# A change to a kernel

A Trainium2 kernel in Tile for eight cores. Each change is traced through the code before it is run; then its result is given, and at the end why.

## The inputs

From the reference program:

~~~python
kernel_name = 'mk_xattn_ffn_d2_seqx_r4_5add20'
~~~

The reference program's inputs, by name, type and shape, before any split over the cores:

~~~text
x: bfloat16 [4, 512, 256]
ctx_1024: bfloat16 [4, 512, 256]
L0_xattn_W_diff: bfloat16 [256, 256]
L0_xattn_b_diff: bfloat16 [256]
L0_xattn_ln_g: bfloat16 [256]
L0_xattn_ln_b: bfloat16 [256]
L0_xattn_W1: bfloat16 [1024, 256]
L0_xattn_b1: bfloat16 [1024]
L0_xattn_W2: bfloat16 [256, 1024]
L0_xattn_b2: bfloat16 [256]
L0_ffn_W_in: bfloat16 [256, 256]
L0_ffn_b_in: bfloat16 [256]
L0_ffn_W_gate: bfloat16 [256, 8]
L0_ffn_b_gate: bfloat16 [8]
L0_ffn_W1: bfloat16 [8, 256, 1024]
L0_ffn_b1: bfloat16 [8, 1024]
L0_ffn_W2: bfloat16 [8, 1024, 256]
L0_ffn_b2: bfloat16 [8, 256]
L0_ffn_W_out: bfloat16 [256, 256]
L0_ffn_b_out: bfloat16 [256]
L1_xattn_Wq: bfloat16 [256, 256]
L1_xattn_bq: bfloat16 [256]
L1_xattn_Wk: bfloat16 [256, 256]
L1_xattn_bk: bfloat16 [256]
L1_xattn_Wv: bfloat16 [256, 256]
L1_xattn_bv: bfloat16 [256]
L1_xattn_Wo: bfloat16 [256, 256]
L1_xattn_bo: bfloat16 [256]
L1_ffn_w_red: bfloat16 [256, 16]
L1_ffn_wg: bfloat16 [8, 16]
L1_ffn_W1: bfloat16 [8, 256, 512]
L1_ffn_b1: bfloat16 [8, 512]
L1_ffn_W2: bfloat16 [8, 512, 256]
L1_ffn_b2: bfloat16 [8, 256]
~~~

## The kernel

This version passes the check below. Parts that the changes do not touch are left out, as marked.

~~~python
import contextlib
import concourse.bass as bass
import concourse.tile as tile
from concourse import mybir
from concourse.masks import make_identity
ACT = mybir.ActivationFunctionType
OP = mybir.AluOpType
AX = mybir.AxisListType
F32 = mybir.dt.float32
F16 = mybir.dt.float16
BF = mybir.dt.bfloat16
P = 128
S_LIM = 75.0
def input_shard_spec():
    b = (("core_a", "core_b"), None, None)
    return {"x": b, "ctx_1024": b}
def kernel(tc, ins, outs):
    nc = tc.nc
    with (
        tc.tile_pool(name="wt", bufs=1) as wt,
        tc.tile_pool(name="act", bufs=1) as sb,
        tc.tile_pool(name="work", bufs=2) as wk,
        tc.tile_pool(name="tp", bufs=2, space=bass.MemoryType.PSUM) as tpp,
    ):
        body(nc, tc, ins, outs, wt, sb, wk, tpp)
def body(nc, tc, ins, outs, wt, sb, wk, tpp):
    pe, dve, act, pool, sp = nc.tensor, nc.vector, nc.scalar, nc.gpsimd, nc.sync
    pools = contextlib.ExitStack()
    psp = pools.enter_context(tc.tile_pool(name="ps", bufs=4, space=bass.MemoryType.PSUM))
    ppp = pools.enter_context(tc.tile_pool(name="pp", bufs=2, space=bass.MemoryType.PSUM))
    def pp_():
        return ppp.tile([P, 512], F32, tag="pp", name="pp")
    def ps():
        return psp.tile([P, 512], F32, tag="ps", name="ps")
    def tp(dt=F16):
        return tpp.tile([P, 1024], dt, tag="tp", name="tp")
    idf = wt.tile([P, P], F32, name="idf")
    make_identity(nc, idf[:])
    ones = wt.tile([1, 512], F16, name="ones")
    pool.memset(ones[:], 1.0)
    half = wt.tile([P, 1], F32, name="half")
    pool.memset(half[:], 0.5)
    warm = wt.tile([P, 1], F32, name="warm")
    act.activation(out=warm[:], in_=half[:], func=ACT.Tanh)
    mhalf = wt.tile([P, 8], F32, name="mhalf")
    pool.memset(mhalf[:], -0.5)
    blk = wt.tile([P, P], BF, name="blk")
    pool.memset(blk[:], 0.0)
    hsel = wt.tile([P, 64], BF, name="hsel")
    pool.memset(hsel[:], 0.0)
    for j in range(4):
        pool.memset(blk[32 * j:32 * j + 32, 32 * j:32 * j + 32], 1.0)
        pool.memset(hsel[32 * j:32 * j + 32, j::20], 1.0)
    pid = sp.partition_id()
    odd = pid % 2
    own = odd * 256
    oth = (1 - odd) * 256
    xf = ins["x"].rearrange("b n d -> (b n) d")
    cf = ins["ctx_1024"].rearrange("b n d -> (b n) d")
    xt = sb.tile([P, 4, 256], BF, name="xt")
    ct = sb.tile([P, 4, 256], BF, name="ct")
    for src, dst in ((xf, xt), (cf, ct)):
        sp.dma_start(out=dst[:, 0:2, :], in_=src[bass.ds(own, 256), :].rearrange("(i p) d -> p i d", p=P))
        sp.dma_start(out=dst[:, 2:4, :], in_=src[bass.ds(oth, 256), :].rearrange("(i p) d -> p i d", p=P))
    def load_w(name, k, n, eng=sp, tag=None):
        t = wt.tile([P, k, n], BF, tag=tag or "w_" + name, name="w_" + name)
        eng.dma_start(out=t[:], in_=ins[name].rearrange("(k p) n -> p k n", p=P))
        return t
    row = {}
    def load_row(n, eng):
        t = wt.tile([1, 256], BF, name="row_" + n)
        eng.dma_start(out=t[:], in_=ins[n].rearrange("(o n) -> o n", o=1))
        row[n] = t[:]
    col_off = {}
    def load_cols(t, n, cnt, r, eng):
        src = ins[n]
        if len(src.shape) == 2:
            src = src.rearrange("e h -> (e h)")
        eng.dma_start(out=t[r:r + cnt, :], in_=src.rearrange("(k p) -> k p", p=P))
        col_off[n] = r
    rowsA = wt.tile([16, 128], BF, name="rowsA")
    rowsB = wt.tile([96, 128], BF, name="rowsB")
    load_row("L0_xattn_b_diff", act)
    load_row("L0_xattn_ln_g", act)
    load_row("L0_xattn_ln_b", act)
    load_cols(rowsA, "L0_xattn_b1", 8, 0, act)
    load_cols(rowsA, "L0_xattn_ln_g", 2, 8, pool)
    load_cols(rowsA, "L0_xattn_ln_b", 2, 10, pool)
    load_cols(rowsA, "L0_ffn_b_in", 2, 12, pool)
    load_row("L0_xattn_b2", pool)
    load_row("L1_xattn_bk", pool)
    load_row("L1_xattn_bv", pool)
    load_row("L1_xattn_bq", pool)
    def load_wT(name, k, n, src=None, dst=None):
        t = dst if dst is not None else wt.tile([P, k, n], BF, name="wT_" + name)[:]
        sp.dma_start_transpose(out=t, in_=ins[name][:, :] if src is None else src)
        return t
    wdT = load_wT("L0_xattn_W_diff", 2, 256)
    ctT = sb.tile([P, 2, 512], BF, name="ctT")
    load_wT("ctx0", 2, 256, cf[bass.ds(own, 256), :], ctT[:, :, 0:256])
    load_wT("ctx1", 2, 256, cf[bass.ds(oth, 256), :], ctT[:, :, 256:512])
    wx1T = load_wT("L0_xattn_W1", 2, 1024)
    wx2T = load_wT("L0_xattn_W2", 8, 256)
    winT = load_wT("L0_ffn_W_in", 2, 256)
    win = load_w("L0_ffn_W_in", 2, 256)
    wk_ = load_w("L1_xattn_Wk", 2, 256)
    wv_ = load_w("L1_xattn_Wv", 2, 256)
    wq_ = load_w("L1_xattn_Wq", 2, 256)
    def load_small(n, shape, src, eng=sp):
        t = wt.tile(shape, BF, name="s_" + n)
        eng.dma_start(out=t[:], in_=src)
        return t
    wgate = load_small("wgate", [P, 2, 8], ins["L0_ffn_W_gate"].rearrange("(k p) n -> p k n", p=P))
    bgate = load_small("bgate", [1, 8], ins["L0_ffn_b_gate"].rearrange("(o n) -> o n", o=1))
    load_cols(rowsB, "L0_ffn_b1", 64, 0, sp)
    load_cols(rowsB, "L1_ffn_b1", 32, 64, sp)
    mw1, mw2 = [], []
    for e in range(8):
        a = wt.tile([P, 2, 1024], BF, tag=f"mw1_{e}", name=f"mw1_{e}")
        sp.dma_start(out=a[:], in_=ins["L0_ffn_W1"][e].rearrange("(k p) n -> p k n", p=P))
        b = wt.tile([P, 8, 256], BF, tag=f"mw2_{e}", name=f"mw2_{e}")
        sp.dma_start(out=b[:], in_=ins["L0_ffn_W2"][e].rearrange("(k p) n -> p k n", p=P))
        mw1.append(a)
        mw2.append(b)
        if e == 0:
# ... lines 126 to 128 left out
            nb2 = load_small("nb2", [8, 256], ins["L1_ffn_b2"][:, :])
            load_row("L0_ffn_b_out", sp)
            load_row("L1_xattn_bo", sp)
            wout = load_w("L0_ffn_W_out", 2, 256)
            wo_ = load_w("L1_xattn_Wo", 2, 256)
    id16 = wt.tile([P, P], F16, name="id16")
    dve.tensor_copy(out=id16[:], in_=idf[:])
    idb = wt.tile([P, P], BF, name="idb")
    dve.tensor_copy(out=idb[:], in_=idf[:])
    def rsqrt(out, in_, n):
        pool.tensor_tensor(out=out, in0=in_, in1=mhalf[0:in_.shape[0], 0:n], op=OP.pow)
    def ln_stats(src, n, tag):
        st = wk.tile([P, n, 6], F32, tag="st" + tag, name="st")
        mv = wk.tile([P, n, 2], F32, tag="mv" + tag, name="mv")
        ve = wk.tile([P, n], F32, tag="ve" + tag, name="ve")
        rs = wk.tile([P, n], F32, tag="rs" + tag, name="rs")
        for i in range(n):
            dve.bn_stats(out=st[:, i, :], in_=src[:, i, :])
            dve.bn_aggr(out=mv[:, i, :], in_=st[:, i, :])
            dve.tensor_scalar(out=ve[:, i:i + 1], in0=mv[:, i, 1:2], scalar1=1e-5, scalar2=None, op0=OP.add)
            rsqrt(rs[:, i:i + 1], ve[:, i:i + 1], 1)
        return mv, rs
    LCLIP = -18.420680743952367
    CL = 256e-8
    TT = sb.tile([P, 2, 4, 256], F32, tag="T1", name="TT")
    TK, TQ = TT[:, 0], TT[:, 1]
    LL = sb.tile([P, 2, 4, 256], F32, tag="L8", name="LL")
    LK, LQ = LL[:, 0], LL[:, 1]
    sums = wk.tile([P, 8], F32, name="sums")
    S = wk.tile([P, 8], F32, name="S")
    lnS = wk.tile([P, 8], F32, name="lnS")
    lim = wk.tile([P, 8], F32, name="lim")
    shf = wk.tile([P, 4], F32, name="shf")
    rinv = wk.tile([P, 8], F32, name="rinv")
    ab = wk.tile([P, 2, 8], F32, name="ab")
    nmr = wk.tile([P, 4], F32, name="nmr")
    lr = sb.tile([P, 4, 256], F16, tag="lr", name="lr")
    diff = sb.tile([P, 2, 256], F16, name="diff")
    mv, rs = ln_stats(xt, 4, "q")
# ... lines 168 to 173 left out
        dve.reduce_sum(out=sums[:, 4:8], in_=TK[:], axis=AX.X)
# ... lines 175 to 181 left out
    for i in range(4):
        dve.tensor_scalar(out=LK[:, i, :], in0=LK[:, i, :], scalar1=lim[:, 4 + i:5 + i], scalar2=shf[:, i:i + 1], op0=OP.max, op1=OP.add)
        dve.scalar_tensor_tensor(out=lr[:, i, :], in0=LQ[:, i, :], scalar=lim[:, i:i + 1], in1=LK[:, i, :], op0=OP.max, op1=OP.subtract)
    dve.reciprocal(out=rinv[:], in_=S[:])
    for j, c in enumerate((0.499 * 256, 0.5 * 256)):
        dve.tensor_scalar(out=ab[:, j, :], in0=rinv[:], scalar1=c, scalar2=None, op0=OP.mult)
    for i in range(2):
        kp = wk.tile([P, 256], F32, name="kp")
        qp = wk.tile([P, 256], F32, name="qp")
        dve.tensor_scalar(out=kp[:], in0=TK[:, i, :], scalar1=ab[:, 0, 4 + i:5 + i], scalar2=ab[:, 1, 4 + i:5 + i], op0=OP.mult, op1=OP.add)
        dve.tensor_scalar(out=kp[:], in0=kp[:], scalar1=CL, scalar2=None, op0=OP.max)
        dve.tensor_scalar(out=qp[:], in0=TQ[:, i, :], scalar1=ab[:, 0, i:i + 1], scalar2=ab[:, 1, i:i + 1], op0=OP.mult, op1=OP.add)
        dve.scalar_tensor_tensor(out=diff[:, i, :], in0=qp[:], scalar=CL, in1=kp[:], op0=OP.max, op1=OP.subtract)
    lrT = sb.tile([P, 2, 512], F16, tag="lrT", name="lrT")
    t = tp()
    for i in range(4):
        for d in range(2):
            pe.transpose(out=t[:, d * 512 + i * P:d * 512 + (i + 1) * P], in_=lr[:, i, d * P:(d + 1) * P], identity=id16[:])
    for d in range(2):
        dve.tensor_copy(out=lrT[:, d, :], in_=t[:, d * 512:(d + 1) * 512])
    diffT = sb.tile([P, 2, 256], F16, name="diffT")
# ... lines 203 to 206 left out
    act.copy(out=diffT[:].rearrange("p a b -> p (a b)"), in_=t[:, 0:512])
    e0 = sb.tile([P, 2, 512], F16, tag="lr", name="e0")
    rsum = wk.tile([P, 2], F32, name="rsum")
    mn = wk.tile([P, 2], F32, name="mn")
    nri = wk.tile([P, 2], F32, name="nri")
    SC = 1.0 / (16.0 * 256.0)
# ... lines 213 to 219 left out
    dve.reciprocal(out=nri[:], in_=rsum[:])
# ... lines 221 to 225 left out
    eT = sb.tile([P, 4, 256], F16, tag="lrT", name="eT")
    eTf = eT[:].rearrange("p a b -> p (a b)")
    dve.tensor_copy(out=eTf[:, 0:512], in_=t[:, 0:512])
    act.copy(out=eTf[:, 512:1024], in_=t[:, 512:1024])
    vW = sb.tile([P, 4, 256], F16, name="vW")
    base = sb.tile([P, 2, 256], F32, tag="rb", name="base")
    qown = sb.tile([P, 2, 256], F32, tag="ra", name="qown")
    for i in range(2):
        dve.tensor_scalar(out=qown[:, i, :], in0=xt[:, i, :], scalar1=mv[:, i, 0:1], scalar2=rs[:, i:i + 1], op0=OP.subtract, op1=OP.mult)
    for i in range(4):
        p = pp_()
        for d in range(2):
            pe.matmul(out=p[:, 0:256], lhsT=ctT[:, d, i * P:(i + 1) * P], rhs=wdT[:, d, :], start=(d == 0), stop=(d == 1))
        dve.tensor_copy(out=vW[:, i, :], in_=p[:, 0:256])
        if i < 2:
            dve.tensor_tensor(out=base[:, i, :], in0=p[:, 0:256], in1=qown[:, i, :], op=OP.add)
    bc = sb.tile([P, 3, 256], F32, name="bc")
    for j, n in enumerate(("L0_xattn_b_diff", "L0_xattn_ln_g", "L0_xattn_ln_b")):
        p = pp_()
        pe.matmul(out=p[:, 0:256], lhsT=ones[:, 0:P], rhs=row[n], start=True, stop=True)
        dve.tensor_copy(out=bc[:, j, :], in_=p[:, 0:256])
    xb = sb.tile([P, 2, 256], F32, name="xb")
    for i in range(2):
        pool.tensor_tensor(out=base[:, i, :], in0=base[:, i, :], in1=bc[:, 0, :], op=OP.add)
        pool.tensor_tensor(out=xb[:, i, :], in0=xt[:, i, :], in1=bc[:, 2, :], op=OP.add)
    cols = {}
    for nmx_, rws, cnt in (("A", rowsA, 14), ("B", rowsB, 96)):
        cc_ = wt.tile([P, cnt], F32, name="cols" + nmx_)
        t = tp(BF)
        pe.transpose(out=t[:, 0:cnt], in_=rws[0:cnt, :], identity=idb[0:cnt, 0:cnt])
        dve.tensor_copy(out=cc_[:], in_=t[:, 0:cnt])
        cols[nmx_] = cc_
    def col(n, j):
        o = col_off[n] + j
        return cols["B" if n in ("L0_ffn_b1", "L1_ffn_b1") else "A"][:, o:o + 1]
    binb = wt.tile([P, 2], BF, name="binb")
    dve.tensor_copy(out=binb[:], in_=cols["A"][:, 12:14])
    f = sb.tile([P, 2, 256], F32, tag="rc", name="f")
    for i in range(2):
# ... lines 265 to 267 left out
        dve.scalar_tensor_tensor(out=f[:, i, :], in0=p[:, 0:256], scalar=nri[:, i:i + 1], in1=base[:, i, :], op0=OP.mult, op1=OP.add)
    def transpose_tok(src16, evac):
        t = tp()
        for d in range(2):
            for i in range(2):
                pe.transpose(out=t[:, d * 256 + i * P:d * 256 + (i + 1) * P], in_=src16[:, i, d * P:(d + 1) * P], identity=id16[:])
        evac(t)
    def normed(src, mv, rs, out):
        for i in range(2):
            dve.tensor_scalar(out=out[:, i, :], in0=src[:, i, :], scalar1=mv[:, i, 0:1], scalar2=rs[:, i:i + 1], op0=OP.subtract, op1=OP.mult)
    def hilo(src, shape, nm):
        hi = wt.tile(shape, F16, name=nm + "hi")
        lo = wt.tile(shape, F16, name=nm + "lo")
        dve.tensor_copy(out=hi[:], in_=src)
        dve.tensor_tensor(out=lo[:], in0=src, in1=hi[:], op=OP.subtract)
        return hi, lo
# ... lines 284 to 287 left out
    wc0 = wt.tile([P, 2, 16], F16, name="wc0")
    pv = p[:, 0:16].rearrange("p (d e) -> p d e", d=2)
    dve.tensor_copy(out=wc0[:, :, 0:8], in_=pv)
    dve.tensor_tensor(out=wc0[:, :, 8:16], in0=pv, in1=wc0[:, :, 0:8], op=OP.subtract)
    p = pp_()
    for k in range(2):
        pe.matmul(out=p[0:1, 0:8], lhsT=binb[:, k:k + 1], rhs=wgate[:, k, :], start=(k == 0), stop=(k == 1))
    bg = wt.tile([1, 8], F32, name="bg")
    dve.tensor_tensor(out=bg[:], in0=p[0:1, 0:8], in1=bgate[:], op=OP.add)
    bgr = wt.tile([1, 16], F16, name="bgr")
    dve.tensor_copy(out=bgr[:, 0:8], in_=bg[:])
    dve.tensor_tensor(out=bgr[:, 8:16], in0=bg[:], in1=bgr[:, 0:8], op=OP.subtract)
    mv, rs = ln_stats(f, 2, "f")
    hn = sb.tile([P, 2, 256], F16, name="hn")
    normed(f, mv, rs, hn)
    hT = sb.tile([P, 2, 256], F16, name="hT")
    def ev(t):
        for d in range(2):
            dve.tensor_scalar(out=hT[:, d, :], in0=t[:, d * 256:(d + 1) * 256], scalar1=col("L0_xattn_ln_g", d), scalar2=col("L0_xattn_ln_b", d), op0=OP.mult, op1=OP.add)
    transpose_tok(hn, ev)
    mid = sb.tile([P, 8, 256], F16, tag="T1", name="mid")
    for k2 in range(4):
        p = ps()
        for kk in range(2):
            k = k2 * 2 + kk
            for d in range(2):
                pe.matmul(out=p[:, kk * 256:(kk + 1) * 256], lhsT=wx1T[:, d, k * P:(k + 1) * P], rhs=hT[:, d, :], start=(d == 0), stop=(d == 1))
        for kk in range(2):
            k = k2 * 2 + kk
            act.activation(out=mid[:, k, :], in_=p[:, kk * 256:(kk + 1) * 256], func=ACT.Gelu, bias=col("L0_xattn_b1", k))
    o = sb.tile([P, 2, 256], F32, tag="ra", name="o")
    for i in range(2):
        p = ps()
        pe.matmul(out=p[:, 0:256], lhsT=ones[:, 0:P], rhs=row["L0_xattn_b2"], start=True, stop=False)
        for k in range(8):
            pe.matmul(out=p[:, 0:256], lhsT=mid[:, k, i * P:(i + 1) * P], rhs=wx2T[:, k, :], start=False, stop=(k == 7))
        dve.tensor_tensor(out=o[:, i, :], in0=p[:, 0:256], in1=f[:, i, :], op=OP.add)
    mv, rs = ln_stats(o, 2, "o")
    x1 = sb.tile([P, 2, 256], F32, tag="rb", name="x1")
    for i in range(2):
        dve.scalar_tensor_tensor(out=o[:, i, :], in0=o[:, i, :], scalar=mv[:, i, 0:1], in1=bc[:, 1, :], op0=OP.subtract, op1=OP.mult)
        dve.scalar_tensor_tensor(out=x1[:, i, :], in0=o[:, i, :], scalar=rs[:, i:i + 1], in1=xb[:, i, :], op0=OP.mult, op1=OP.add)
    def router(xsrc, wc, bias, nm):
        mv, rs = ln_stats(xsrc, 2, nm)
        xc = wk.tile([P, 2, 256], F32, tag="xn", bufs=1, name="xc")
        hi = wk.tile([P, 2, 256], F16, tag="xhi", bufs=1, name="xhi")
        lo = wk.tile([P, 2, 256], F16, tag="xlo", bufs=1, name="xlo")
        for i in range(2):
            dve.tensor_scalar(out=hi[:, i, :], in0=xsrc[:, i, :], scalar1=mv[:, i, 0:1], scalar2=rs[:, i:i + 1], op0=OP.subtract, op1=OP.mult)
        for i in range(2):
            dve.tensor_scalar(out=xc[:, i, :], in0=xsrc[:, i, :], scalar1=mv[:, i, 0:1], scalar2=None, op0=OP.subtract)
            dve.scalar_tensor_tensor(out=lo[:, i, :], in0=xc[:, i, :], scalar=rs[:, i:i + 1], in1=hi[:, i, :], op0=OP.mult, op1=OP.subtract)
        hiT = sb.tile([P, 2, 256], F16, name=nm + "hiT")
        loT = sb.tile([P, 2, 256], F16, name=nm + "loT")
        transpose_tok(hi, lambda t: dve.tensor_copy(out=hiT[:].rearrange("p a b -> p (a b)"), in_=t[:, 0:512]))
        transpose_tok(lo, lambda t: act.copy(out=loT[:].rearrange("p a b -> p (a b)"), in_=t[:, 0:512]))
        lg = wk.tile([P, 2, 8], F32, tag="lg", name="lg")
        p = ps()
        for i in range(2):
            pi = p[:, i * 16:(i + 1) * 16]
            if bias is not None:
                pe.matmul(out=pi, lhsT=ones[:, 0:P], rhs=bias[:], start=True, stop=False)
            for d in range(2):
                pe.matmul(out=pi, lhsT=hiT[:, d, i * P:(i + 1) * P], rhs=wc[:, d, :], start=(bias is None and d == 0), stop=False)
            for d in range(2):
                pe.matmul(out=pi, lhsT=loT[:, d, i * P:(i + 1) * P], rhs=wc[:, d, :], start=False, stop=(d == 1))
        dve.tensor_reduce(out=lg[:], in_=p[:, 0:32].rearrange("p (i a e) -> p i e a", i=2, a=2), axis=AX.X, op=OP.add)
        return hiT, lg
    def route_T(route, nm):
        r16 = wk.tile([P, 2, 8], F16, tag="r16", name="r16")
        dve.tensor_copy(out=r16[:], in_=route[:])
        t = tp()
        for i in range(2):
            pe.transpose(out=t[0:8, i * P:(i + 1) * P], in_=r16[:, i, :], identity=id16[:])
        rT = sb.tile([8, 256], F16, name=nm)
        dve.tensor_copy(out=rT[:], in_=t[0:8, 0:256])
        return rT
    hiT, lg = router(x1, wc0, bgr, "r0")
    tT = sb.tile([P, 2, 256], F16, name="tT")
    p = ps()
    for k in range(2):
        for d in range(2):
            pe.matmul(out=p[:, k * 256:(k + 1) * 256], lhsT=win[:, d, k * P:(k + 1) * P], rhs=hiT[:, d, :], start=(d == 0), stop=(d == 1))
    for k in range(2):
        act.activation(out=tT[:, k, :], in_=p[:, k * 256:(k + 1) * 256], func=ACT.Identity, bias=col("L0_ffn_b_in", k))
    mx8 = wk.tile([P, 2, 8], F32, name="mx8")
    route = sb.tile([P, 2, 8], F32, name="route")
    ex = wk.tile([P, 2, 8], F32, name="ex")
    den = wk.tile([P, 2], F32, name="den")
    for i in range(2):
        dve.max(out=mx8[:, i, :], in_=lg[:, i, :])
    lgm = wk.tile([P, 2, 8], F32, name="lgm")
    dve.tensor_tensor(out=lgm[:], in0=lg[:], in1=mx8[:, :, 0:1].to_broadcast([P, 2, 8]), op=OP.subtract)
    act.activation(out=ex[:], in_=lgm[:], func=ACT.Exp)
    msk = wk.tile([P, 2, 8], F32, name="msk")
    dve.tensor_tensor(out=msk[:], in0=lg[:], in1=mx8[:, :, 1:2].to_broadcast([P, 2, 8]), op=OP.is_ge)
    dve.tensor_tensor(out=ex[:], in0=ex[:], in1=msk[:], op=OP.mult)
    dve.reduce_sum(out=den[:], in_=ex[:], axis=AX.X)
    dve.reciprocal(out=den[:], in_=den[:])
    dve.tensor_tensor(out=route[:], in0=ex[:], in1=den[:].unsqueeze(2).to_broadcast([P, 2, 8]), op=OP.mult)
    rT = route_T(route, "rT0")
    wgf = wt.tile([8, 16], F32, name="wgf")
    wgs = wt.tile([8, 16], F32, name="wgs")
    wss = wt.tile([8, 1], F32, name="wss")
    wrs = wt.tile([8, 1], F32, name="wrs")
    dve.tensor_tensor(out=wgs[:], in0=wg[:], in1=wg[:], op=OP.mult)
    dve.reduce_sum(out=wss[:], in_=wgs[:], axis=AX.X)
    dve.tensor_scalar(out=wss[:], in0=wss[:], scalar1=1e-8, scalar2=None, op0=OP.max)
    rsqrt(wrs[:], wss[:], 1)
    dve.tensor_scalar(out=wgf[:], in0=wg[:], scalar1=wrs[:], scalar2=None, op0=OP.mult)
    p = pp_()
    pe.transpose(out=p[0:16, 0:8], in_=wgf[:], identity=idf[0:8, 0:8])
    wgT = wt.tile([16, 8], F32, name="wgT")
    dve.tensor_copy(out=wgT[:], in_=p[0:16, 0:8])
    t = ppp.tile([P, 1024], BF, tag="pp", name="ppb")
    for d in range(2):
        pe.transpose(out=t[0:16, d * P:(d + 1) * P], in_=wred[:, d, :], identity=idb[:])
    wredT = wt.tile([16, 2, P], F32, name="wredT")
    dve.tensor_copy(out=wredT[:].rearrange("p a b -> p (a b)"), in_=t[0:16, 0:256])
# ... lines 407 to 409 left out
    wc1 = wt.tile([P, 2, 16], F16, name="wc1")
# ... lines 411 to 413 left out
    wqp = wt.tile([P, 2, 16, 32], BF, name="wqp")
    wkp = wt.tile([P, 2, 16, 32], BF, name="wkp")
    bqp = wt.tile([1, 16, 32], BF, name="bqp")
    bkp = wt.tile([1, 16, 32], BF, name="bkp")
# ... lines 418 to 428 left out
    kT = sb.tile([P, 4, 512], F16, name="kT")
# ... lines 430 to 435 left out
    vA = sb.tile([P, 4, 16, 17], F16, name="vA")
# ... lines 437 to 443 left out
    bq16 = wt.tile([1, 512], BF, name="bq16")
    pool.tensor_scalar(out=bq16[:], in0=bqpf, scalar1=0.0625, scalar2=None, op0=OP.mult)
    qq = wt.tile([P, 4, P], BF, name="qq")
# ... lines 447 to 453 left out
    kz = wk.tile([P, 4, 512], BF, tag="md", name="kz")
# ... lines 455 to 458 left out
    n2 = wt.tile([16, 1], F32, name="n2")
    p = pp_()
    for g in range(4):
        pe.matmul(out=p[0:16, :], lhsT=hsel[:, g * 16:(g + 1) * 16], rhs=kz[:, g, :], start=(g == 0), stop=(g == 3))
    dve.reduce_max(out=n2[:], in_=p[0:16, :], axis=AX.X)
    n2m = wt.tile([1, 1], F32, name="n2m")
    p = pp_()
    pe.transpose(out=p[0:1, 0:16], in_=n2[:], identity=idf[0:16, 0:16])
    dve.reduce_max(out=n2m[:], in_=p[0:1, 0:16], axis=AX.X)
    safe = wt.tile([1, 1], mybir.dt.int32, name="safe")
    dve.tensor_scalar(out=safe[:], in0=n2m[:], scalar1=S_LIM * S_LIM / 32.0, scalar2=None, op0=OP.is_lt)
    is_safe = nc.values_load(safe[0:1, 0:1], min_val=0, max_val=1)
    pools.close()
    psp = pools.enter_context(tc.tile_pool(name="ps1", bufs=6, space=bass.MemoryType.PSUM, reuse_waits="tile"))
    acc = sb.tile([P, 2, 256], F32, tag="ra", name="acc")
    p = ps()
    for i in range(2):
        pe.matmul(out=p[:, i * 256:(i + 1) * 256], lhsT=rT[:, i * P:(i + 1) * P], rhs=mb2[:], start=True, stop=True)
    dve.tensor_copy(out=acc[:].rearrange("p a b -> p (a b)"), in_=p[:])
    for e in range(8):
        md = wk.tile([P, 8, 256], F16, tag="md", name="md")
        for k2 in range(4):
            p = ps()
            for kk in range(2):
                k = k2 * 2 + kk
                for d in range(2):
                    pe.matmul(out=p[:, kk * 256:(kk + 1) * 256], lhsT=mw1[e][:, d, k * P:(k + 1) * P], rhs=tT[:, d, :], start=(d == 0), stop=(d == 1))
            for kk in range(2):
                k = k2 * 2 + kk
                b = col("L0_ffn_b1", e * 8 + k)
                if k % 3 == 1:
                    dve.tensor_scalar(out=md[:, k, :], in0=p[:, kk * 256:(kk + 1) * 256], scalar1=b, scalar2=0.0, op0=OP.add, op1=OP.max)
                else:
                    act.activation(out=md[:, k, :], in_=p[:, kk * 256:(kk + 1) * 256], func=ACT.Relu, bias=b)
        p = ps()
        for i in range(2):
            for k in range(8):
                pe.matmul(out=p[:, i * 256:(i + 1) * 256], lhsT=md[:, k, i * P:(i + 1) * P], rhs=mw2[e][:, k, :], start=(k == 0), stop=(k == 7))
        for i in range(2):
            dve.scalar_tensor_tensor(out=acc[:, i, :], in0=p[:, i * 256:(i + 1) * 256], scalar=route[:, i, e:e + 1], in1=acc[:, i, :], op0=OP.mult, op1=OP.add)
    acc16 = sb.tile([P, 2, 256], F16, name="acc16")
    dve.tensor_copy(out=acc16[:], in_=acc[:])
    accT = sb.tile([P, 2, 256], F16, name="accT")
    transpose_tok(acc16, lambda t: dve.tensor_copy(out=accT[:].rearrange("p a b -> p (a b)"), in_=t[:, 0:512]))
    x2 = sb.tile([P, 2, 256], F32, tag="rc", name="x2")
# ... lines 504 to 510 left out
    for e in range(8):
        a = wt.tile([P, 2048], BF, tag=f"mw1_{e}", name=f"nw_{e}")
        v1 = a[:, 0:1024].rearrange("p (k n) -> p k n", k=2)
        v2 = a[:, 1024:2048].rearrange("p (k n) -> p k n", k=4)
        sp.dma_start(out=v1, in_=ins["L1_ffn_W1"][e].rearrange("(k p) n -> p k n", p=P))
        sp.dma_start(out=v2, in_=ins["L1_ffn_W2"][e].rearrange("(k p) n -> p k n", p=P))
        nw1.append(v1)
        nw2.append(v2)
    mv, rs = ln_stats(x2, 2, "a")
    xa = sb.tile([P, 2, 256], F16, name="xa")
    normed(x2, mv, rs, xa)
    xaT = sb.tile([P, 2, 256], F16, name="xaT")
    transpose_tok(xa, lambda t: dve.tensor_copy(out=xaT[:].rearrange("p a b -> p (a b)"), in_=t[:, 0:512]))
    qT = sb.tile([P, 4, 256], F16, name="qT")
    for g2 in range(2):
        p = ps()
        for gg in range(2):
            g = g2 * 2 + gg
            pe.matmul(out=p[:, gg * 256:(gg + 1) * 256], lhsT=bqpf[:, g * P:(g + 1) * P], rhs=ones[:, 0:256], start=True, stop=False)
            for d in range(2):
                pe.matmul(out=p[:, gg * 256:(gg + 1) * 256], lhsT=wqpf[:, d, g * P:(g + 1) * P], rhs=xaT[:, d, :], start=False, stop=(d == 1))
        act.copy(out=qT[:, g2 * 2:g2 * 2 + 2, :].rearrange("p a b -> p (a b)"), in_=p[:])
    with tc.If(is_safe == 0, preferred_fallthrough_block=False):
        nm = sb.tile([P, 2, 16, 32], F16, name="nm")
        pool.memset(nm[:], 0.0)
        mx = sb.tile([P, 2, 16], F32, name="mx")
        for g in range(4):
# ... lines 538 to 550 left out
    cx = sb.tile([P, 2, 16, 17], F32, name="cx")
    with tc.tile_pool(name="ps2", bufs=3, space=bass.MemoryType.PSUM, reuse_waits="tile") as ps2:
        for g in range(4):
            pts = []
            for j in range(4):
                pt = wk.tile([P, 4, 256], BF, tag=f"pt{j}", name=f"pt{j}")
                p = ps2.tile([P, 1024], F32, tag="ps2", name="ps2")
# ... lines 558 to 561 left out
            po = tpp.tile([P, 512], F32, tag="tp", name="po")
# ... lines 563 to 568 left out
    psp = pools.enter_context(tc.tile_pool(name="ps3", bufs=6, space=bass.MemoryType.PSUM, reuse_waits="tile"))
    rden = wk.tile([P, 2, 16], F32, name="rden")
    dve.reciprocal(out=rden[:], in_=cx[:, :, :, 16])
    cx16 = sb.tile([P, 2, 256], F16, name="cx16")
    for i in range(2):
        dve.tensor_tensor(out=cx16[:, i, :].rearrange("p (h d) -> p h d", d=16), in0=cx[:, i, :, 0:16], in1=rden[:, i, :].unsqueeze(2).to_broadcast([P, 16, 16]), op=OP.mult)
    cxT = sb.tile([P, 2, 256], F16, name="cxT")
    transpose_tok(cx16, lambda t: dve.tensor_copy(out=cxT[:].rearrange("p a b -> p (a b)"), in_=t[:, 0:512]))
    x3 = sb.tile([P, 2, 256], F32, tag="ra", name="x3")
# ... lines 578 to 583 left out
    hT1, lg = router(x3, wc1, None, "r1")
    gate = sb.tile([P, 2, 8], F32, name="gate")
    mx1 = wk.tile([P, 2], F32, name="mx1")
    sm = wk.tile([P, 2], F32, name="sm")
    ex1 = wk.tile([P, 2, 8], F32, name="ex1")
    lgm1 = wk.tile([P, 2, 8], F32, name="lgm1")
# ... lines 590 to 592 left out
    dve.reduce_sum(out=sm[:], in_=ex1[:], axis=AX.X)
    dve.reciprocal(out=sm[:], in_=sm[:])
    dve.scalar_tensor_tensor(out=gate[:], in0=lgm1[:], scalar=0.0, in1=sm[:].unsqueeze(2).to_broadcast([P, 2, 8]), op0=OP.is_ge, op1=OP.mult)
    gT = route_T(gate, "gT")
    acc1 = sb.tile([P, 2, 256], F32, tag="rb", name="acc1")
# ... lines 598 to 601 left out
    mine = sb.tile([P, 2, 256], BF, name="mine")
    for e in range(8):
        md = wk.tile([P, 4, 256], F16, tag="md", name="md1")
        for k2 in range(2):
# ... lines 606 to 620 left out
    every = sb.tile([P, 8, 512], BF, tag="L8", name="every")
# ... lines 622 to 627 left out
    sp.dma_start(out=of, in_=every[:].rearrange("p r (i d) -> p r i d", i=2))
    pools.close()
~~~

## The check

Each version is built for the chip and then run in the instruction-level simulator with its race detector on. The run must end, and the outputs must be finite and agree with the reference within bounds. A version can fail by a data race, a semaphore race, a deadlock, NaN or inf, wrong values, a read of memory that it has not written, or a refusal by the build. The simulator fills memory that was never written with NaN and refuses most reads of bytes that still belong to an earlier tile. Tile gives a tile its slot at its first write; tiles of one tag take their slots in the order in which the code first writes them, while other ready work may be reordered; a deadlock over slots is found when the kernel is built.

## Change 1, to the kernel above

~~~diff
--- before.py
+++ after.py
@@ -55,13 +55,16 @@
     odd = pid % 2
     own = odd * 256
     oth = (1 - odd) * 256
+    odd_a = act.partition_id() % 2
+    own_a = odd_a * 256
+    oth_a = (1 - odd_a) * 256
     xf = ins["x"].rearrange("b n d -> (b n) d")
     cf = ins["ctx_1024"].rearrange("b n d -> (b n) d")
     xt = sb.tile([P, 4, 256], BF, name="xt")
     ct = sb.tile([P, 4, 256], BF, name="ct")
-    for src, dst in ((xf, xt), (cf, ct)):
-        sp.dma_start(out=dst[:, 0:2, :], in_=src[bass.ds(own, 256), :].rearrange("(i p) d -> p i d", p=P))
-        sp.dma_start(out=dst[:, 2:4, :], in_=src[bass.ds(oth, 256), :].rearrange("(i p) d -> p i d", p=P))
+    for eng, src, dst, o0, o1 in ((sp, xf, xt, own, oth), (act, cf, ct, own_a, oth_a)):
+        eng.dma_start(out=dst[:, 0:2, :], in_=src[bass.ds(o0, 256), :].rearrange("(i p) d -> p i d", p=P))
+        eng.dma_start(out=dst[:, 2:4, :], in_=src[bass.ds(o1, 256), :].rearrange("(i p) d -> p i d", p=P))
     def load_w(name, k, n, eng=sp, tag=None):
         t = wt.tile([P, k, n], BF, tag=tag or "w_" + name, name="w_" + name)
         eng.dma_start(out=t[:], in_=ins[name].rearrange("(k p) n -> p k n", p=P))
@@ -80,10 +83,7 @@
         col_off[n] = r
     rowsA = wt.tile([16, 128], BF, name="rowsA")
     rowsB = wt.tile([96, 128], BF, name="rowsB")
-    load_row("L0_xattn_b_diff", act)
-    load_row("L0_xattn_ln_g", act)
-    load_row("L0_xattn_ln_b", act)
-    load_cols(rowsA, "L0_xattn_b1", 8, 0, act)
+    load_cols(rowsA, "L0_xattn_b1", 8, 0, pool)
     load_cols(rowsA, "L0_xattn_ln_g", 2, 8, pool)
     load_cols(rowsA, "L0_xattn_ln_b", 2, 10, pool)
     load_cols(rowsA, "L0_ffn_b_in", 2, 12, pool)
@@ -99,13 +99,16 @@
     ctT = sb.tile([P, 2, 512], BF, name="ctT")
     load_wT("ctx0", 2, 256, cf[bass.ds(own, 256), :], ctT[:, :, 0:256])
     load_wT("ctx1", 2, 256, cf[bass.ds(oth, 256), :], ctT[:, :, 256:512])
-    wx1T = load_wT("L0_xattn_W1", 2, 1024)
-    wx2T = load_wT("L0_xattn_W2", 8, 256)
-    winT = load_wT("L0_ffn_W_in", 2, 256)
     win = load_w("L0_ffn_W_in", 2, 256)
     wk_ = load_w("L1_xattn_Wk", 2, 256)
     wv_ = load_w("L1_xattn_Wv", 2, 256)
     wq_ = load_w("L1_xattn_Wq", 2, 256)
+    bc = sb.tile([P, 3, 256], BF, name="bc")
+    for j, n in enumerate(("L0_xattn_b_diff", "L0_xattn_ln_g", "L0_xattn_ln_b")):
+        sp.dma_start(out=bc[:, j, :], in_=ins[n].rearrange("(o n) -> o n", o=1).to_broadcast([P, 256]))
+    wx1T = load_wT("L0_xattn_W1", 2, 1024)
+    wx2T = load_wT("L0_xattn_W2", 8, 256)
+    winT = load_wT("L0_ffn_W_in", 2, 256)
     def load_small(n, shape, src, eng=sp):
         t = wt.tile(shape, BF, name="s_" + n)
         eng.dma_start(out=t[:], in_=src)
@@ -135,18 +138,17 @@
     dve.tensor_copy(out=id16[:], in_=idf[:])
     idb = wt.tile([P, P], BF, name="idb")
     dve.tensor_copy(out=idb[:], in_=idf[:])
-    def rsqrt(out, in_, n):
-        pool.tensor_tensor(out=out, in0=in_, in1=mhalf[0:in_.shape[0], 0:n], op=OP.pow)
+    def rsqrt(out, in_, eps):
+        n = in_.shape[-1]
+        pool.scalar_tensor_tensor(out=out, in0=in_, scalar=eps, in1=mhalf[0:in_.shape[0], 0:n], op0=OP.add, op1=OP.pow)
     def ln_stats(src, n, tag):
         st = wk.tile([P, n, 6], F32, tag="st" + tag, name="st")
         mv = wk.tile([P, n, 2], F32, tag="mv" + tag, name="mv")
-        ve = wk.tile([P, n], F32, tag="ve" + tag, name="ve")
         rs = wk.tile([P, n], F32, tag="rs" + tag, name="rs")
         for i in range(n):
             dve.bn_stats(out=st[:, i, :], in_=src[:, i, :])
             dve.bn_aggr(out=mv[:, i, :], in_=st[:, i, :])
-            dve.tensor_scalar(out=ve[:, i:i + 1], in0=mv[:, i, 1:2], scalar1=1e-5, scalar2=None, op0=OP.add)
-            rsqrt(rs[:, i:i + 1], ve[:, i:i + 1], 1)
+            rsqrt(rs[:, i:i + 1], mv[:, i, 1:2], 1e-5)
         return mv, rs
     LCLIP = -18.420680743952367
     CL = 256e-8
@@ -188,9 +190,9 @@
     for i in range(2):
         kp = wk.tile([P, 256], F32, name="kp")
         qp = wk.tile([P, 256], F32, name="qp")
-        dve.tensor_scalar(out=kp[:], in0=TK[:, i, :], scalar1=ab[:, 0, 4 + i:5 + i], scalar2=ab[:, 1, 4 + i:5 + i], op0=OP.mult, op1=OP.add)
+        act.activation(out=kp[:], in_=TK[:, i, :], func=ACT.Identity, scale=ab[:, 0, 4 + i:5 + i], bias=ab[:, 1, 4 + i:5 + i])
+        act.activation(out=qp[:], in_=TQ[:, i, :], func=ACT.Identity, scale=ab[:, 0, i:i + 1], bias=ab[:, 1, i:i + 1])
         dve.tensor_scalar(out=kp[:], in0=kp[:], scalar1=CL, scalar2=None, op0=OP.max)
-        dve.tensor_scalar(out=qp[:], in0=TQ[:, i, :], scalar1=ab[:, 0, i:i + 1], scalar2=ab[:, 1, i:i + 1], op0=OP.mult, op1=OP.add)
         dve.scalar_tensor_tensor(out=diff[:, i, :], in0=qp[:], scalar=CL, in1=kp[:], op0=OP.max, op1=OP.subtract)
     lrT = sb.tile([P, 2, 512], F16, tag="lrT", name="lrT")
     t = tp()
@@ -231,7 +233,7 @@
     base = sb.tile([P, 2, 256], F32, tag="rb", name="base")
     qown = sb.tile([P, 2, 256], F32, tag="ra", name="qown")
     for i in range(2):
-        dve.tensor_scalar(out=qown[:, i, :], in0=xt[:, i, :], scalar1=mv[:, i, 0:1], scalar2=rs[:, i:i + 1], op0=OP.subtract, op1=OP.mult)
+        pool.tensor_scalar(out=qown[:, i, :], in0=xt[:, i, :], scalar1=mv[:, i, 0:1], scalar2=rs[:, i:i + 1], op0=OP.subtract, op1=OP.mult)
     for i in range(4):
         p = pp_()
         for d in range(2):
@@ -239,11 +241,6 @@
         dve.tensor_copy(out=vW[:, i, :], in_=p[:, 0:256])
         if i < 2:
             dve.tensor_tensor(out=base[:, i, :], in0=p[:, 0:256], in1=qown[:, i, :], op=OP.add)
-    bc = sb.tile([P, 3, 256], F32, name="bc")
-    for j, n in enumerate(("L0_xattn_b_diff", "L0_xattn_ln_g", "L0_xattn_ln_b")):
-        p = pp_()
-        pe.matmul(out=p[:, 0:256], lhsT=ones[:, 0:P], rhs=row[n], start=True, stop=True)
-        dve.tensor_copy(out=bc[:, j, :], in_=p[:, 0:256])
     xb = sb.tile([P, 2, 256], F32, name="xb")
     for i in range(2):
         pool.tensor_tensor(out=base[:, i, :], in0=base[:, i, :], in1=bc[:, 0, :], op=OP.add)
@@ -297,95 +294,6 @@
     bgr = wt.tile([1, 16], F16, name="bgr")
     dve.tensor_copy(out=bgr[:, 0:8], in_=bg[:])
     dve.tensor_tensor(out=bgr[:, 8:16], in0=bg[:], in1=bgr[:, 0:8], op=OP.subtract)
-    mv, rs = ln_stats(f, 2, "f")
-    hn = sb.tile([P, 2, 256], F16, name="hn")
-    normed(f, mv, rs, hn)
-    hT = sb.tile([P, 2, 256], F16, name="hT")
-    def ev(t):
-        for d in range(2):
-            dve.tensor_scalar(out=hT[:, d, :], in0=t[:, d * 256:(d + 1) * 256], scalar1=col("L0_xattn_ln_g", d), scalar2=col("L0_xattn_ln_b", d), op0=OP.mult, op1=OP.add)
-    transpose_tok(hn, ev)
-    mid = sb.tile([P, 8, 256], F16, tag="T1", name="mid")
-    for k2 in range(4):
-        p = ps()
-        for kk in range(2):
-            k = k2 * 2 + kk
-            for d in range(2):
-                pe.matmul(out=p[:, kk * 256:(kk + 1) * 256], lhsT=wx1T[:, d, k * P:(k + 1) * P], rhs=hT[:, d, :], start=(d == 0), stop=(d == 1))
-        for kk in range(2):
-            k = k2 * 2 + kk
-            act.activation(out=mid[:, k, :], in_=p[:, kk * 256:(kk + 1) * 256], func=ACT.Gelu, bias=col("L0_xattn_b1", k))
-    o = sb.tile([P, 2, 256], F32, tag="ra", name="o")
-    for i in range(2):
-        p = ps()
-        pe.matmul(out=p[:, 0:256], lhsT=ones[:, 0:P], rhs=row["L0_xattn_b2"], start=True, stop=False)
-        for k in range(8):
-            pe.matmul(out=p[:, 0:256], lhsT=mid[:, k, i * P:(i + 1) * P], rhs=wx2T[:, k, :], start=False, stop=(k == 7))
-        dve.tensor_tensor(out=o[:, i, :], in0=p[:, 0:256], in1=f[:, i, :], op=OP.add)
-    mv, rs = ln_stats(o, 2, "o")
-    x1 = sb.tile([P, 2, 256], F32, tag="rb", name="x1")
-    for i in range(2):
-        dve.scalar_tensor_tensor(out=o[:, i, :], in0=o[:, i, :], scalar=mv[:, i, 0:1], in1=bc[:, 1, :], op0=OP.subtract, op1=OP.mult)
-        dve.scalar_tensor_tensor(out=x1[:, i, :], in0=o[:, i, :], scalar=rs[:, i:i + 1], in1=xb[:, i, :], op0=OP.mult, op1=OP.add)
-    def router(xsrc, wc, bias, nm):
-        mv, rs = ln_stats(xsrc, 2, nm)
-        xc = wk.tile([P, 2, 256], F32, tag="xn", bufs=1, name="xc")
-        hi = wk.tile([P, 2, 256], F16, tag="xhi", bufs=1, name="xhi")
-        lo = wk.tile([P, 2, 256], F16, tag="xlo", bufs=1, name="xlo")
-        for i in range(2):
-            dve.tensor_scalar(out=hi[:, i, :], in0=xsrc[:, i, :], scalar1=mv[:, i, 0:1], scalar2=rs[:, i:i + 1], op0=OP.subtract, op1=OP.mult)
-        for i in range(2):
-            dve.tensor_scalar(out=xc[:, i, :], in0=xsrc[:, i, :], scalar1=mv[:, i, 0:1], scalar2=None, op0=OP.subtract)
-            dve.scalar_tensor_tensor(out=lo[:, i, :], in0=xc[:, i, :], scalar=rs[:, i:i + 1], in1=hi[:, i, :], op0=OP.mult, op1=OP.subtract)
-        hiT = sb.tile([P, 2, 256], F16, name=nm + "hiT")
-        loT = sb.tile([P, 2, 256], F16, name=nm + "loT")
-        transpose_tok(hi, lambda t: dve.tensor_copy(out=hiT[:].rearrange("p a b -> p (a b)"), in_=t[:, 0:512]))
-        transpose_tok(lo, lambda t: act.copy(out=loT[:].rearrange("p a b -> p (a b)"), in_=t[:, 0:512]))
-        lg = wk.tile([P, 2, 8], F32, tag="lg", name="lg")
-        p = ps()
-        for i in range(2):
-            pi = p[:, i * 16:(i + 1) * 16]
-            if bias is not None:
-                pe.matmul(out=pi, lhsT=ones[:, 0:P], rhs=bias[:], start=True, stop=False)
-            for d in range(2):
-                pe.matmul(out=pi, lhsT=hiT[:, d, i * P:(i + 1) * P], rhs=wc[:, d, :], start=(bias is None and d == 0), stop=False)
-            for d in range(2):
-                pe.matmul(out=pi, lhsT=loT[:, d, i * P:(i + 1) * P], rhs=wc[:, d, :], start=False, stop=(d == 1))
-        dve.tensor_reduce(out=lg[:], in_=p[:, 0:32].rearrange("p (i a e) -> p i e a", i=2, a=2), axis=AX.X, op=OP.add)
-        return hiT, lg
-    def route_T(route, nm):
-        r16 = wk.tile([P, 2, 8], F16, tag="r16", name="r16")
-        dve.tensor_copy(out=r16[:], in_=route[:])
-        t = tp()
-        for i in range(2):
-            pe.transpose(out=t[0:8, i * P:(i + 1) * P], in_=r16[:, i, :], identity=id16[:])
-        rT = sb.tile([8, 256], F16, name=nm)
-        dve.tensor_copy(out=rT[:], in_=t[0:8, 0:256])
-        return rT
-    hiT, lg = router(x1, wc0, bgr, "r0")
-    tT = sb.tile([P, 2, 256], F16, name="tT")
-    p = ps()
-    for k in range(2):
-        for d in range(2):
-            pe.matmul(out=p[:, k * 256:(k + 1) * 256], lhsT=win[:, d, k * P:(k + 1) * P], rhs=hiT[:, d, :], start=(d == 0), stop=(d == 1))
-    for k in range(2):
-        act.activation(out=tT[:, k, :], in_=p[:, k * 256:(k + 1) * 256], func=ACT.Identity, bias=col("L0_ffn_b_in", k))
-    mx8 = wk.tile([P, 2, 8], F32, name="mx8")
-    route = sb.tile([P, 2, 8], F32, name="route")
-    ex = wk.tile([P, 2, 8], F32, name="ex")
-    den = wk.tile([P, 2], F32, name="den")
-    for i in range(2):
-        dve.max(out=mx8[:, i, :], in_=lg[:, i, :])
-    lgm = wk.tile([P, 2, 8], F32, name="lgm")
-    dve.tensor_tensor(out=lgm[:], in0=lg[:], in1=mx8[:, :, 0:1].to_broadcast([P, 2, 8]), op=OP.subtract)
-    act.activation(out=ex[:], in_=lgm[:], func=ACT.Exp)
-    msk = wk.tile([P, 2, 8], F32, name="msk")
-    dve.tensor_tensor(out=msk[:], in0=lg[:], in1=mx8[:, :, 1:2].to_broadcast([P, 2, 8]), op=OP.is_ge)
-    dve.tensor_tensor(out=ex[:], in0=ex[:], in1=msk[:], op=OP.mult)
-    dve.reduce_sum(out=den[:], in_=ex[:], axis=AX.X)
-    dve.reciprocal(out=den[:], in_=den[:])
-    dve.tensor_tensor(out=route[:], in0=ex[:], in1=den[:].unsqueeze(2).to_broadcast([P, 2, 8]), op=OP.mult)
-    rT = route_T(route, "rT0")
     wgf = wt.tile([8, 16], F32, name="wgf")
     wgs = wt.tile([8, 16], F32, name="wgs")
     wss = wt.tile([8, 1], F32, name="wss")
@@ -393,7 +301,7 @@
     dve.tensor_tensor(out=wgs[:], in0=wg[:], in1=wg[:], op=OP.mult)
     dve.reduce_sum(out=wss[:], in_=wgs[:], axis=AX.X)
     dve.tensor_scalar(out=wss[:], in0=wss[:], scalar1=1e-8, scalar2=None, op0=OP.max)
-    rsqrt(wrs[:], wss[:], 1)
+    rsqrt(wrs[:], wss[:], 0.0)
     dve.tensor_scalar(out=wgf[:], in0=wg[:], scalar1=wrs[:], scalar2=None, op0=OP.mult)
     p = pp_()
     pe.transpose(out=p[0:16, 0:8], in_=wgf[:], identity=idf[0:8, 0:8])
@@ -467,15 +375,84 @@
     dve.reduce_max(out=n2m[:], in_=p[0:1, 0:16], axis=AX.X)
     safe = wt.tile([1, 1], mybir.dt.int32, name="safe")
     dve.tensor_scalar(out=safe[:], in0=n2m[:], scalar1=S_LIM * S_LIM / 32.0, scalar2=None, op0=OP.is_lt)
-    is_safe = nc.values_load(safe[0:1, 0:1], min_val=0, max_val=1)
-    pools.close()
-    psp = pools.enter_context(tc.tile_pool(name="ps1", bufs=6, space=bass.MemoryType.PSUM, reuse_waits="tile"))
-    acc = sb.tile([P, 2, 256], F32, tag="ra", name="acc")
-    p = ps()
-    for i in range(2):
-        pe.matmul(out=p[:, i * 256:(i + 1) * 256], lhsT=rT[:, i * P:(i + 1) * P], rhs=mb2[:], start=True, stop=True)
-    dve.tensor_copy(out=acc[:].rearrange("p a b -> p (a b)"), in_=p[:])
-    for e in range(8):
+    mv, rs = ln_stats(f, 2, "f")
+    hn = sb.tile([P, 2, 256], F16, name="hn")
+    normed(f, mv, rs, hn)
+    hT = sb.tile([P, 2, 256], F16, name="hT")
+    def ev(t):
+        for d in range(2):
+            dve.tensor_scalar(out=hT[:, d, :], in0=t[:, d * 256:(d + 1) * 256], scalar1=col("L0_xattn_ln_g", d), scalar2=col("L0_xattn_ln_b", d), op0=OP.mult, op1=OP.add)
+    transpose_tok(hn, ev)
+    mid = sb.tile([P, 8, 256], F16, tag="T1", name="mid")
+    for k2 in range(4):
+        p = ps()
+        for kk in range(2):
+            k = k2 * 2 + kk
+            for d in range(2):
+                pe.matmul(out=p[:, kk * 256:(kk + 1) * 256], lhsT=wx1T[:, d, k * P:(k + 1) * P], rhs=hT[:, d, :], start=(d == 0), stop=(d == 1))
+        for kk in range(2):
+            k = k2 * 2 + kk
+            act.activation(out=mid[:, k, :], in_=p[:, kk * 256:(kk + 1) * 256], func=ACT.Gelu, bias=col("L0_xattn_b1", k))
+    o = sb.tile([P, 2, 256], F32, tag="ra", name="o")
+    po2 = [ps(), ps()]
+    for i in range(2):
+        pe.matmul(out=po2[i][:, 0:256], lhsT=ones[:, 0:P], rhs=row["L0_xattn_b2"], start=True, stop=False)
+    for k in range(8):
+        for i in range(2):
+            pe.matmul(out=po2[i][:, 0:256], lhsT=mid[:, k, i * P:(i + 1) * P], rhs=wx2T[:, k, :], start=False, stop=(k == 7))
+    for i in range(2):
+        dve.tensor_tensor(out=o[:, i, :], in0=po2[i][:, 0:256], in1=f[:, i, :], op=OP.add)
+    mv, rs = ln_stats(o, 2, "o")
+    x1 = sb.tile([P, 2, 256], F32, tag="rb", name="x1")
+    for i in range(2):
+        dve.scalar_tensor_tensor(out=o[:, i, :], in0=o[:, i, :], scalar=mv[:, i, 0:1], in1=bc[:, 1, :], op0=OP.subtract, op1=OP.mult)
+        dve.scalar_tensor_tensor(out=x1[:, i, :], in0=o[:, i, :], scalar=rs[:, i:i + 1], in1=xb[:, i, :], op0=OP.mult, op1=OP.add)
+    def router(xsrc, wc, bias, nm, early=None):
+        mv, rs = ln_stats(xsrc, 2, nm)
+        xc = wk.tile([P, 2, 256], F32, tag="xn", bufs=1, name="xc")
+        hi = wk.tile([P, 2, 256], F16, tag="xhi", bufs=1, name="xhi")
+        lo = wk.tile([P, 2, 256], F16, tag="xlo", bufs=1, name="xlo")
+        for i in range(2):
+            dve.tensor_scalar(out=hi[:, i, :], in0=xsrc[:, i, :], scalar1=mv[:, i, 0:1], scalar2=rs[:, i:i + 1], op0=OP.subtract, op1=OP.mult)
+        for i in range(2):
+            dve.tensor_scalar(out=xc[:, i, :], in0=xsrc[:, i, :], scalar1=mv[:, i, 0:1], scalar2=None, op0=OP.subtract)
+            dve.scalar_tensor_tensor(out=lo[:, i, :], in0=xc[:, i, :], scalar=rs[:, i:i + 1], in1=hi[:, i, :], op0=OP.mult, op1=OP.subtract)
+        hiT = sb.tile([P, 2, 256], F16, name=nm + "hiT")
+        loT = sb.tile([P, 2, 256], F16, name=nm + "loT")
+        transpose_tok(hi, lambda t: dve.tensor_copy(out=hiT[:].rearrange("p a b -> p (a b)"), in_=t[:, 0:512]))
+        if early:
+            early(hiT)
+        transpose_tok(lo, lambda t: act.copy(out=loT[:].rearrange("p a b -> p (a b)"), in_=t[:, 0:512]))
+        lg = wk.tile([P, 2, 8], F32, tag="lg", name="lg")
+        p = ps()
+        for i in range(2):
+            pi = p[:, i * 16:(i + 1) * 16]
+            if bias is not None:
+                pe.matmul(out=pi, lhsT=ones[:, 0:P], rhs=bias[:], start=True, stop=False)
+            for d in range(2):
+                pe.matmul(out=pi, lhsT=hiT[:, d, i * P:(i + 1) * P], rhs=wc[:, d, :], start=(bias is None and d == 0), stop=False)
+            for d in range(2):
+                pe.matmul(out=pi, lhsT=loT[:, d, i * P:(i + 1) * P], rhs=wc[:, d, :], start=False, stop=(d == 1))
+        dve.tensor_reduce(out=lg[:], in_=p[:, 0:32].rearrange("p (i a e) -> p i e a", i=2, a=2), axis=AX.X, op=OP.add)
+        return hiT, lg
+    def route_T(route, nm):
+        r16 = wk.tile([P, 2, 8], F16, tag="r16", name="r16")
+        dve.tensor_copy(out=r16[:], in_=route[:])
+        t = tp()
+        for i in range(2):
+            pe.transpose(out=t[0:8, i * P:(i + 1) * P], in_=r16[:, i, :], identity=id16[:])
+        rT = sb.tile([8, 256], F16, name=nm)
+        dve.tensor_copy(out=rT[:], in_=t[0:8, 0:256])
+        return rT
+    tT = sb.tile([P, 2, 256], F16, name="tT")
+    def make_t(hiT):
+        p = ps()
+        for k in range(2):
+            for d in range(2):
+                pe.matmul(out=p[:, k * 256:(k + 1) * 256], lhsT=win[:, d, k * P:(k + 1) * P], rhs=hiT[:, d, :], start=(d == 0), stop=(d == 1))
+        for k in range(2):
+            act.activation(out=tT[:, k, :], in_=p[:, k * 256:(k + 1) * 256], func=ACT.Identity, bias=col("L0_ffn_b_in", k))
+    def moe0_w1(e):
         md = wk.tile([P, 8, 256], F16, tag="md", name="md")
         for k2 in range(4):
             p = ps()
@@ -490,6 +467,34 @@
                     dve.tensor_scalar(out=md[:, k, :], in0=p[:, kk * 256:(kk + 1) * 256], scalar1=b, scalar2=0.0, op0=OP.add, op1=OP.max)
                 else:
                     act.activation(out=md[:, k, :], in_=p[:, kk * 256:(kk + 1) * 256], func=ACT.Relu, bias=b)
+        return md
+    hiT, lg = router(x1, wc0, bgr, "r0", make_t)
+    pools.close()
+    psp = pools.enter_context(tc.tile_pool(name="ps1", bufs=6, space=bass.MemoryType.PSUM, reuse_waits="tile"))
+    md0 = moe0_w1(0)
+    mx8 = wk.tile([P, 2, 8], F32, name="mx8")
+    route = sb.tile([P, 2, 8], F32, name="route")
+    ex = wk.tile([P, 2, 8], F32, name="ex")
+    den = wk.tile([P, 2], F32, name="den")
+    for i in range(2):
+        dve.max(out=mx8[:, i, :], in_=lg[:, i, :])
+    lgm = wk.tile([P, 2, 8], F32, name="lgm")
+    dve.tensor_tensor(out=lgm[:], in0=lg[:], in1=mx8[:, :, 0:1].to_broadcast([P, 2, 8]), op=OP.subtract)
+    act.activation(out=ex[:], in_=lgm[:], func=ACT.Exp)
+    msk = wk.tile([P, 2, 8], F32, name="msk")
+    dve.tensor_tensor(out=msk[:], in0=lg[:], in1=mx8[:, :, 1:2].to_broadcast([P, 2, 8]), op=OP.is_ge)
+    dve.tensor_tensor(out=ex[:], in0=ex[:], in1=msk[:], op=OP.mult)
+    dve.reduce_sum(out=den[:], in_=ex[:], axis=AX.X)
+    dve.reciprocal(out=den[:], in_=den[:])
+    dve.tensor_tensor(out=route[:], in0=ex[:], in1=den[:].unsqueeze(2).to_broadcast([P, 2, 8]), op=OP.mult)
+    rT = route_T(route, "rT0")
+    acc = sb.tile([P, 2, 256], F32, tag="ra", name="acc")
+    p = ps()
+    for i in range(2):
+        pe.matmul(out=p[:, i * 256:(i + 1) * 256], lhsT=rT[:, i * P:(i + 1) * P], rhs=mb2[:], start=True, stop=True)
+    dve.tensor_copy(out=acc[:].rearrange("p a b -> p (a b)"), in_=p[:])
+    for e in range(8):
+        md = md0 if e == 0 else moe0_w1(e)
         p = ps()
         for i in range(2):
             for k in range(8):
@@ -530,6 +535,7 @@
             for d in range(2):
                 pe.matmul(out=p[:, gg * 256:(gg + 1) * 256], lhsT=wqpf[:, d, g * P:(g + 1) * P], rhs=xaT[:, d, :], start=False, stop=(d == 1))
         act.copy(out=qT[:, g2 * 2:g2 * 2 + 2, :].rearrange("p a b -> p (a b)"), in_=p[:])
+    is_safe = nc.values_load(safe[0:1, 0:1], min_val=0, max_val=1)
     with tc.If(is_safe == 0, preferred_fallthrough_block=False):
         nm = sb.tile([P, 2, 16, 32], F16, name="nm")
         pool.memset(nm[:], 0.0)
~~~

### Trace

1. Hunks in order.
 - Hunk 1: `odd_a`, `own_a`, `oth_a` are built from `act.partition_id()`, and the two `ct` loads go to the ScalarE queue.
 - Hunk 2: three `load_row` calls go; `L0_xattn_b1` columns load from `pool`.
 - Hunk 3: `bc` becomes BF, filled by three broadcast DMAs; three transposed loads move later.
 - Hunk 4: `rsqrt` becomes a pool `scalar_tensor_tensor`; `ve` goes.
 - Hunk 5: `kp` and `qp` first writes move to ScalarE.
 - Hunks 6 and 7: `qown` moves to pool; the matmul fill of `bc` goes.
 - Hunks 8 and 9: the layer-0 FFN and router leave their old place; the `wss` caller passes 0.0.
 - Hunk 10: the block returns after `safe`, with `po2`, `early`, `make_t`, `moe0_w1`; `pools.close()` follows the router.
 - Hunks 11 and 12: `md0` feeds expert 0; `values_load` moves to just before `tc.If`.

2. Hunk 1. Do both engines use their own value? `sp` gets `own, oth`; `act` gets `own_a, oth_a`, computed from its own partition id. For odd = 0 the rows are 0..255 and 256..511; for odd = 1 they are swapped. Both stay within the 512 rows. The two `ct` writes cover `[:, 0:2]` and `[:, 2:4]`, all four blocks. These are plain DMAs, and every transpose still leaves from `sp`, so there is one transposing stream.

3. Hunk 2. Who still reads the removed rows? The printed readers of `row[...]` for `b_diff`, `ln_g` and `ln_b` were the removed `bc` loop. `row["L0_xattn_b2"]` is still loaded. Lines 284 to 287 and most of 418 to 458 are left out, so a hidden reader cannot be excluded. `rowsA` rows 0..7, 8..9, 10..11 and 12..13 are all written, matching `rws[0:cnt, :]` with cnt = 14.

4. Hunk 3. `ins[n].rearrange("(o n) -> o n", o=1)` is [1, 256], broadcast to [128, 256]; the destination `bc[:, j, :]` is [128, 256], for j = 0, 1, 2. Does the DMA cast? The old row tiles were BF and loaded on HWDGE, which cannot cast, so the input is BF and `bc` is BF. The Trainium skill's DMA page lets a source repeat, while a destination may not; here each destination element is named once. The old fill was 1.0 times a BF value, so the same numbers result. Readers are `bc[:, 0, :]` and `bc[:, 2, :]` on pool and `bc[:, 1, :]` as `in1` on VectorE, both engines converting on load. All have their DMA traced before them. The delayed `wx1T`, `wx2T` and `winT` are still issued before any use.

5. Hunk 4. Shapes: `mv[:, i, 1:2]` is [128, 1], so n = 1, and `mhalf[0:128, 0:1]` matches. For `wss[:]`, [8, 1] gives `mhalf[0:8, 0:1]`. The value is (var + 1e-5) ^ -0.5, as before; for `wss` it is (wss + 0) ^ -0.5, with wss at least 1e-8. No NaN arises. All operands are SBUF, which GpSimd may read. Is a two-operation form with an immediate legal on pool? The Trainium skill does not say. `pow` on pool runs already in the old `tensor_tensor`, and pool ran `tensor_scalar` with an immediate. This stays a refusal risk that no printed line closes. A left-out caller passing the old count 1 would now add 1.0; the printed callers are both converted.

6. Hunk 5. i = 0: ScalarE computes `ab0 * TK + ab1` into `kp` with [P, 1] fp32 scale and bias, then `qp`; VectorE maxes `kp` in place and subtracts. The Trainium skill's ScalarE page gives func(scale * in + bias) with per-partition pointer operands, so this is the same formula with one rounding fewer. `ab` is written by VectorE first, and Tile orders the cross-engine read. `kp` and `qp` have two slots, used by i = 0 and 1.

7. Hunk 6. `pool.tensor_scalar` reads BF `xt` with `mv` and `rs`, both fp32 pointers. `rs` comes from a previous pool instruction on the same partitions, so each Q7 core reads its own 16. At this line `mv, rs` are still the "q" pair of `ln_stats(xt, 4, "q")` in the printed lines. `base` adds PSUM and `qown` on VectorE, one PSUM input only.

8. Hunks 8 and 9. Do the preparation lines now traced first need anything from the moved block? `wgf`, `wgT` and `wredT` use weights and constants, and `n2` and `safe` also use the context, through `kT` and `kz`; none of `hT`, `x1`, `route` appears in the printed ones. The left-out lines up to 458 are not shown. Helpers `normed` and `transpose_tok` keep their place above.

9. Slots. `T1`: `TT`, then `mid`; `TT` is last read by the `kp`/`qp` lines. `ra`: `qown`, `o`, `acc`, `x3`; `o` is last read into `x1`, before `acc`. `rb`: `base`, `x1`, `acc1`; `base` is last read into `f`. `rc`: `f`, `x2`; `f` is last read into `o`. `md`, two slots: `kz` takes one, `md0` the other, `md1` takes the one of `kz` after the `n2` matmuls, and `md2` the one of `md0`, whose expert 0 matmuls are traced before `moe0_w1(2)`. None of these tags has its order reversed.

10. PSUM. Banks are 4 `ps` + 2 `pp` + 2 `tp` = 8. The `mid` loop takes four `ps` tiles. `po2` takes two, held together: 2 of 4, in separate banks. For k = 0, i = 0 and 1 accumulate with `start=False` after each bias matmul opened its own bank; k = 7 stops both. The interleave clears no neighbour, since `first_mm` reaches one bank only. Next `make_t` takes one and `lg` another. In `make_t` two groups share a bank, but k = 0 ends before k = 1 starts, and finished data is not cleared, only bits.

11. Pool close. After `router`, `pools.close()` frees 6 banks and `ps1` takes 6; 6 + 2 = 8. No printed later line calls `pp_()`. The last old tile, read by `tensor_reduce` into `lg`, is a tracked tile, and the new pool waits per tile on reuse. `ps()` looks up `psp` at call time, so `moe0_w1(0)` draws from `ps1`. Is `tT` written before `moe0_w1(0)`? `make_t` runs inside `router` after `hiT` is evacuated and writes `tT[:, 0]` and `tT[:, 1]`.

12. Hunk 11. `md = md0 if e == 0 else moe0_w1(e)`: e = 0 uses column offset 0, e = 1 offset 8, e = 7 offset 56 up to 63, within the 64 rows. `route` and `acc` are complete before expert 0 accumulates. `hiT` feeds only `tT`. No expert is computed twice.

13. Hunk 12. `is_safe` is first read by `tc.If`, now straight below the load. `safe` has its own tag in a one-slot pool and keeps its value. No printed line between the old and new place names `is_safe`.

14. Space: `bc` shrinks from 3072 to 1536 bytes, the rows and `ve` tiles vanish, and no SBUF tile is added.

15. Weighing. No race, cycle of slots or changed value is found. The remaining danger is a refusal of `pool.scalar_tensor_tensor` with add and pow, then a left-out caller of the old `rsqrt` signature. The riskiest new access is the first `ps1` write after the early close, which the per-tile wait of `reuse_waits="tile"` closes. The forecast is that the version passes.

Verdict before the run: it passes the check (chance of passing: 77 in 100).

### Result

The version was refused by the build.

~~~text
ValueError: I-259: Engine Pool is invalid for TensorScalarPtr instruction. Must be DVE. A scalar_tensor_tensor runs only on the Vector engine (DVE), and the compiler refuses the program. Use nc.vector.scalar_tensor_tensor
~~~

## Trying a fix

Step 5 names this risk: I-259 refuses Pool for the instruction behind `pool.scalar_tensor_tensor` in `rsqrt`, the only such printed call, which the change introduced. The repair needs forms Pool accepts: `tensor_scalar` adds `eps` into `out`, then the former `tensor_tensor` takes the power, keeping VectorE and `ve` out of the path.

~~~diff
--- before.py
+++ after.py
@@ -141,5 +141,6 @@
     def rsqrt(out, in_, eps):
         n = in_.shape[-1]
-        pool.scalar_tensor_tensor(out=out, in0=in_, scalar=eps, in1=mhalf[0:in_.shape[0], 0:n], op0=OP.add, op1=OP.pow)
+        pool.tensor_scalar(out=out, in0=in_, scalar1=eps, scalar2=None, op0=OP.add)
+        pool.tensor_tensor(out=out, in0=out, in1=mhalf[0:in_.shape[0], 0:n], op=OP.pow)
     def ln_stats(src, n, tag):
         st = wk.tile([P, n, 6], F32, tag="st" + tag, name="st")
~~~

Both Pool forms occur in the earlier kernel, `tensor_scalar` with an immediate and `tensor_tensor` with pow, so I-259 should go. The in-place power reads the same partitions that the add wrote, and Tile orders the two. The values stay (var + 1e-5) ^ -0.5, and no tile is added. What remains is a fault that the refusal hid: a left-out caller still passing 1, or a clash in the moved block. Chance of passing: 82 in 100.

The patched version passed the check.

The run confirms that the build accepts a one-operation `tensor_scalar` followed by the in-place `tensor_tensor` power on Pool, and that the outputs agree; the patched version was not run on a chip. The patch cures the fault and gives up the merging into one instruction. Of the work in `ln_stats`, only the addition leaves VectorE: `dve.bn_stats` and `dve.bn_aggr` stay. No other printed line needs mending.

## Why change 1 failed

The rule comes from the build's message: a `scalar_tensor_tensor` runs only on the Vector engine. The engine and the kind of instruction decide; shapes, memories and values play no part. Before the change the helper was a Pool `tensor_tensor` and the addition a `dve.tensor_scalar`, both accepted. The two-operation `pool.tensor_scalar` that fills `qown` is accepted too, so the refusal does not reach that form.

On a chip. The build refuses this version, so no program exists and nothing reaches a chip.

The trace in hindsight. The forecast was wrong at step 5. It reached the deciding line, asked "Is a two-operation form with an immediate legal on pool?" and left it as a risk, and step 15 weighed toward a pass. The support offered was that `pow` runs on Pool in `tensor_tensor` and that Pool ran `tensor_scalar`; neither shows that a different instruction is allowed there. The printed code gave a hint, not proof: every other printed `scalar_tensor_tensor` is on `dve`, while the printed Pool compute calls are `memset`, `tensor_tensor` and `tensor_scalar`.

Step 1 puts the new `pools.close()` in hunk 10; hunk 10 removes the old one, and the new one is in hunk 11. Step 12 says that `hiT` feeds only `tT`, but inside `router` it also feeds the logit matmuls. Neither slip changes the verdict.

Step 15 named a second risk, a left-out caller that still passes the count 1. The patched version keeps the new signature and passed, so no such caller took the outputs out of bounds, though the printed lines do not show that there is none.

To carry over. When a change adds a `scalar_tensor_tensor` or moves one, check the engine against that instruction itself: it runs only on the Vector engine, and Pool refuses it although Pool takes `tensor_tensor` with `pow` and `tensor_scalar`.
